# A change to a kernel

A Trainium2 kernel in raw Bass. Each change is traced through the code before it is run; then its result is given, and at the end why.

## The inputs

From the reference program:

~~~python
kernel_name = 'mk_macaron_d2_jaxref_r8_512e28'
~~~

The reference program's inputs, by name, type and shape:

~~~text
L0_attn_x: float32 [2, 512, 256]
L0_attn_Wq: float32 [256, 256]
L0_attn_bq: float32 [256]
L0_attn_Wk: float32 [64, 256]
L0_attn_bk: float32 [64]
L0_attn_Wv: float32 [64, 256]
L0_attn_bv: float32 [64]
L0_attn_Wo: float32 [256, 256]
L0_attn_bo: float32 [256]
L0_ffn_classifier_w: float32 [12, 256]
L0_ffn_e_score_correction_bias: float32 [12]
L0_ffn_gate_w: float32 [8, 128, 256]
L0_ffn_up_w: float32 [8, 128, 256]
L0_ffn_down_w: float32 [8, 256, 128]
L1_attn_W_qkvz: float32 [256, 12288]
L1_attn_W_ba: float32 [256, 64]
L1_attn_conv_weight: float32 [8192, 1, 4]
L1_attn_A_log: float32 [32]
L1_attn_dt_bias: float32 [32]
L1_attn_norm_weight: float32 [128]
L1_attn_W_out: float32 [4096, 256]
L1_ffn_gate_w: float32 [256, 8]
L1_ffn_gate_b: float32 [8]
L1_ffn_fc1_w: float32 [8, 256, 1024]
L1_ffn_fc1_b: float32 [8, 1024]
L1_ffn_fc2_w: float32 [8, 1024, 256]
L1_ffn_fc2_b: float32 [8, 256]
L1_ffn_alpha: float32 [8]
~~~

## The kernel

This version passes the check below. Parts that the changes do not touch are left out, as marked.

~~~python
from contextlib import ExitStack, contextmanager
import numpy as np
import concourse.bass as bass
from concourse import mybir
ALU = mybir.AluOpType
ACT = mybir.ActivationFunctionType
F32 = mybir.dt.float32
U32 = mybir.dt.uint32
BF16 = mybir.dt.bfloat16
AX_X = mybir.AxisListType.X
P = 128
BANK = 512
B, T, D = 2, 512, 256
NTOK = B * T
NT = NTOK // P
KD = D // P
# ... lines 17 to 20 left out
SLOT = 32
# ... lines 22 to 26 left out
C = 64
# ... lines 28 to 31 left out
NBC = NCH * B
BASE = 16
# ... lines 34 to 51 left out
class Model:
    def __init__(self, nc, ctx):
        self.nc = nc
        sb = lambda name, shape: ctx.enter_context(nc.sbuf_tensor(name, shape, F32))
        self.x = sb("x_res", [P, NT, D])
        self.xn = sb("xn", [P, NT, D])
        self.xnT = sb("xnT", [P, KD, NTOK])
# ... lines 59 to 64 left out
class LayerNorm:
    def __init__(self, nc, sem, m):
        self.nc, self.m = nc, m
        self.chain = sem("ln_chain")
# ... lines 69 to 73 left out
    def vector(self, dve):
# ... lines 75 to 85 left out
        for t in range(NT):
            nc.vector.tensor_scalar(m.xn[:, t, :], m.x[:, t, :], m.mv[:, t, 0:1], m.rstd[:, t:t + 1],
                                    ALU.subtract, ALU.mult).then_inc(self.xn_ready, 1)
    def tensor(self, pe, banks):
        m = self.m
        for t in range(NT):
# ... lines 92 to 94 left out
            for k in range(KD):
                last = pe.transpose(banks[t % 2][:, k * P:(k + 1) * P], m.xn[:, t, k * P:(k + 1) * P], m.ident[:])
# ... lines 97 to 133 left out
def moe_zero(nc, m, tag, clsT, bias, gateT, upT, downT, iota_in):
    with ExitStack() as ctx:
        sb = lambda name, shape, dt=F32: ctx.enter_context(nc.sbuf_tensor(f"{tag}_{name}", shape, dt))
        sem = ctx.enter_context(semaphores(nc, tag))
        ps = ctx.enter_context(nc.psum_tensor(f"{tag}_ps", [P, 8, BANK], F32))
# ... lines 139 to 147 left out
        ix = sb("ix", [P, NT, 8], U32)
# ... lines 149 to 153 left out
        down_w = [sb(f"down{s}", [P, D]) for s in range(2)]
# ... lines 155 to 166 left out
        chain_sem = sem("chain")
        H_FREE, Y_FREE, A_FREE = 2, 8, 2
        gate_b, up_b, y_b, r_b = [ps[:, i] for i in (0, 1)], [ps[:, i] for i in (2, 3)], [ps[:, i] for i in (4, 5)], ps[:, 6]
# ... lines 170 to 172 left out
        def _(sp):
# ... lines 174 to 176 left out
            with sp.Fori(0, STEPS) as i:
                for s in range(2):
                    sp.wait_ge(y_ready, i * 8 + (4 * s - 4 + Y_FREE))
                    e = 2 * i + s
                    sp.dma_start(gate_w[s][:], gateT[bass.ds(e, 1)].rearrange("a (k p) i -> p (a k) i", p=P)).then_inc(w_loaded[s], 16)
                    sp.dma_start(up_w[s][:], upT[bass.ds(e, 1)].rearrange("a (k p) i -> p (a k) i", p=P)).then_inc(w_loaded[s], 16)
                    sp.dma_start(down_w[s][:], downT[bass.ds(e, 1)].rearrange("a p d -> p (a d)")).then_inc(w_loaded[s], 16)
        @block.scalar
        def _(act):
            ln.scalar(act, y_b)
# ... lines 187 to 194 left out
        def _(pe):
            pe.sem_inc(y_ready, Y_FREE)
            ln.tensor(pe, y_b)
# ... lines 198 to 213 left out
            def down(i, u):
                pe.wait_ge(h_ready, i * UNITS + (u + 1 + H_FREE))
                for p in range(2):
                    pe.wait_ge(acc_done, i * 2 * UNITS + (2 * u + p - 1 + A_FREE))
                    for q in range(2):
                        last = pe.matmul(y_b[p][:, q * D:(q + 1) * D], h[u % 2][:, (2 * p + q) * P:(2 * p + q + 1) * P],
# ... lines 220 to 228 left out
        def _(dve):
# ... lines 230 to 238 left out
            nc.vector.tensor_tensor(logit[:], lg, wide(red), ALU.subtract).then_inc(shifted, 1)
# ... lines 240 to 248 left out
            for t in range(NT):
                nc.vector.scalar_tensor_tensor(out=m.x[:, t, :], in0=m.xn[:, t, :], scalar=zero_w[:, t:t + 1],
# ... lines 251 to 256 left out
            def accumulate(i, u):
                half = u % 2
                dve.wait_ge(acc_done, i * 2 * UNITS + (2 * u + A_FREE))
                for p in range(2):
                    dve.wait_ge(y_ready, i * 2 * UNITS + (2 * u + p + 1 + Y_FREE))
                    for q in range(2):
                        t = half * HT + 2 * p + q
                        last = nc.vector.scalar_tensor_tensor(
                            out=m.x[:, t, :], in0=y_b[p][:, q * D:(q + 1) * D],
                            scalar=w[:, bass.ds(2 * i + u // 2, 1), t], in1=m.x[:, t, :], op0=ALU.mult, op1=ALU.add)
                    last.then_inc(acc_done, 1)
            with dve.Fori(0, STEPS) as i:
                hidden(i, 0)
                for u in range(1, UNITS):
                    hidden(i, u)
# ... lines 272 to 285 stand in the diff
    ones = np.ones((P, P), np.float32)
    group, expert = r // E1, r % E1
    same = expert[:, None] == expert[None, :]
    groups = (same & (group[:, None] < group[None, :])).astype(np.float32)
    count = (expert[:, None] == np.arange(E1)[None, :]).astype(np.float32)
    e = np.arange(E1)
# ... lines 292 to 300 stand in the diff
        sem = ctx.enter_context(semaphores(nc, tag))
        ps = ctx.enter_context(nc.psum_tensor(f"{tag}_ps", [P, 8, BANK], F32))
        ln = LayerNorm(nc, sem, m)
        gw = sb("gw", [P, KD, E1])
        gbias = sb("gbias", [P, E1])
        alpha_b = sb("alpha_b", [P, E1])
        iota = sb("iota", [P, E1])
        b2 = sb("b2", [E1, D])
        route = sb("route", [P, R_WIDTH])
# ... lines 310 to 313 left out
        ix = sb("ix", [P, NT, 8], U32)
        ixf = sb("ixf", [P, NT, 2])
        hot = sb("hot", [P, 2, NT, E1])
        either = sb("either", [P, NT, E1])
        totals = sb("totals", [P, P])
        over = sb("over", [P, E1, E1 - 1])
        extra = sb("extra", [P, E1])
# ... lines 321 to 333 stand in the diff
        owner = sb("owner", [P, TILES - E1], mybir.dt.int32)
        wt = sb("wt", [P, NT, E1])
        w = sb("w", [P, 2 * NT])
        w1 = sb("w1", [P, E1, KD, F1])
        w2 = sb("w2", [P, E1, NF, D])
        b1 = sb("b1", [P, E1, NF])
        b1_now = [sb(f"b1_now{s}", [P, NF]) for s in range(2)]
        w1_now = sb("w1_now", [P, 2, KD, F1 // 2])
        xs = sb("xs", [P, RING, D])
        ys = sb("ys", [P, 3, D])
        xT = [sb(f"xT{s}", [P, KD, P]) for s in range(2)]
        wT = sb("wT", [E1, NTOK])
        hT = [m.xnT[:, s, :].rearrange("p (f n) -> p f n", f=NF) for s in range(2)]
        gathered = [m.xn, m.xnT[:].rearrange("p k n -> p (k n)").rearrange("p (t d) -> p t d", t=NT)]
# ... lines 348 to 356 left out
        place_ready = sem("place_ready")
# ... lines 358 to 360 left out
        token_ready = sem("token_ready")
        tokens_found = sem("tokens_found")
        tokens_ready = sem("tokens_ready")
        xs_loaded = [sem(f"xs_loaded{n}") for n in range(RING)]
# ... lines 365 to 368 left out
        b2_ready = sem("b2_ready")
        b2_added = sem("b2_added")
# ... lines 371 to 376 left out
        y_copied = sem("y_copied")
        ys_stored = [sem(f"ys_stored{n}") for n in range(3)]
        ys_back = [sem(f"ys_back{t}") for t in range(NT)]
        chain_sem = sem("chain")
        h_b, y_b, r_b, t_b = [ps[:, i] for i in range(4)], [ps[:, i] for i in (4, 5)], ps[:, 6], ps[:, 7]
# ... lines 382 to 384 left out
        tile_rows = lambda rows, n: rows[n * P:(n + 1) * P, :]
        @block.sync
        def _(sp):
# ... lines 388 to 391 left out
            sp.dma_start(route[:], route_in).then_inc(small_loaded, 16)
            sp.dma_start(b2[:], fc2_b).then_inc(small_loaded, 16)
            sp.dma_start(b1[:], fc1_b.rearrange("e p f -> p e f")).then_inc(small_loaded, 16)
            for e in range(E1):
                if e == 1:
                    sp.wait_ge(ln.xn_ready, NT)
# ... lines 398 to 425 stand in the diff
            act.wait_ge(shifted, 1)
            nc.scalar.activation(expd[:], logit[:], ACT.Exp).then_inc(exp_ready, 1)
            act.wait_ge(small_loaded, SMALL)
            act.wait_ge(owner_ready, 1)
            for i in range(TILES):
                bias = b1[:, i, :] if i < E1 else b1_now[i % 2][:]
                if i >= E1:
                    e = nc.scalar.value_load(owner[0:1, i - E1:i - E1 + 1], min_val=0, max_val=E1 - 1)
                    nc.scalar.activation(b1_now[i % 2][:], b1[:, bass.ds(e, 1), :].rearrange("p a f -> p (a f)"),
# ... lines 435 to 438 left out
                for half in range(2):
                    act.wait_ge(fc1_ready, 2 * i + half + 1)
                    for q in range(HT):
                        f = half * HT + q
                        last = nc.scalar.activation(hT[i % 2][:, f, :], h_b[2 * (i % 2) + half][:, q * P:(q + 1) * P], ACT.Gelu,
# ... lines 444 to 449 left out
        def _(pe):
            ln.tensor(pe, y_b)
# ... lines 452 to 456 left out
            last.then_inc(logits_ready, 1)
            pe.wait_ge(hot_ready, 2)
            picks = hot[:].rearrange("p r t e -> p (r t e)")
            pe.matmul(y_b[0][:, 0:P], picks, route[:, R_ONES:R_ONES + P], start=True, stop=True).then_inc(totals_ready, 1)
            pe.matmul(y_b[1][:, 0:P], route[:, R_BEFORE:R_BEFORE + P], picks, start=True, stop=False)
# ... lines 462 to 472 stand in the diff
            expert = {}
            def turn(i):
                pe.wait_ge(xs_loaded[i % RING], 16 * (i // RING + 1))
                if i >= 2:
                    pe.wait_ge(xT_copied, i - 1)
                for k in range(KD):
                    last = pe.transpose(x_b[i % 2][:, k * P:(k + 1) * P], xs[:, i % RING, k * P:(k + 1) * P], m.ident[:])
                last.then_inc(turned, 1)
            def first(i):
# ... lines 482 to 488 left out
                for half in range(2):
# ... lines 490 to 493 left out
                    for q in range(HT):
                        f = half * HT + q
                        for k in range(KD):
                            last = pe.matmul(h_b[2 * (i % 2) + half][:, q * P:(q + 1) * P], of(k, f), xT[i % 2][:, k, :],
                                             start=(k == 0), stop=(k == KD - 1))
                    last.then_inc(fc1_ready, 1)
            def second(i):
                of = (lambda f: w2[:, i, f, :]) if i < E1 else (
                    lambda f: w2[:, bass.ds(expert[i], 1), f, :].rearrange("p a d -> p (a d)"))
                pe.wait_ge(h_ready, 2 * (i + 1))
                if i >= 2:
                    pe.wait_ge(y_copied, i - 1)
                for f in range(NF):
                    last = pe.matmul(y_b[i % 2][:, 0:D], hT[i % 2][:, f, :], of(f), start=(f == 0), stop=(f == NF - 1))
# ... lines 508 to 510 left out
            for i in range(TILES):
                first(i)
                if i + 2 < TILES:
# ... lines 514 to 516 left out
            second(TILES - 1)
            pe.wait_ge(weights_ready, 1)
            pe.wait_ge(xT_copied, TILES)
# ... lines 520 to 523 left out
            for g in range(4):
                pe.wait_ge(wT_copied, g // 2 + 1)
                pe.wait_ge(h_ready, 2 * TILES)
                for q in range(2):
                    t = 2 * g + q
                    last = pe.matmul(h_b[g][:, q * D:(q + 1) * D], wT[:, t * P:(t + 1) * P], b2[:], start=True, stop=True)
                last.then_inc(b2_ready, 1)
        @block.vector
        def _(dve):
# ... lines 533 to 552 left out
            nc.vector.tensor_tensor(logit[:], logit[:], m8[:, :, 0:1].broadcast_to([P, NT, E1]), ALU.subtract).then_inc(shifted, 1)
            dve.wait_ge(totals_ready, 1)
            nc.vector.tensor_copy(totals[:], y_b[0][:, 0:P]).then_inc(totals_copied, 1)
# ... lines 556 to 558 left out
            rank = y_b[1][:, 0:P].rearrange("p (j e) -> p j e", j=2 * NT)
            number = y_b[1][:, P:P + E1]
            every = lambda a: a[:, None, :].broadcast_to([P, 2 * NT, E1])
            picked = hot[:].rearrange("p r t e -> p (r t) e")
            chain(nc.vector.tensor_tensor(over[:], number[:, :, None].broadcast_to([P, E1, E1 - 1]),
                                          route[:, None, R_STEPS:R_STEPS + E1 - 1].broadcast_to([P, E1, E1 - 1]), ALU.is_gt))
            chain(nc.vector.tensor_reduce(extra[:], over[:], AX_X, ALU.add))
            chain(nc.vector.tensor_tensor(lower[:], route[:, R_LOWER:R_LOWER + E1 * E1].rearrange("p (a b) -> p a b", a=E1),
# ... lines 567 to 570 left out
            chain(nc.vector.tensor_reduce(rank_f[:], held[:], AX_X, ALU.add))
            chain(nc.vector.tensor_tensor(above[:], each(rank_f), route[:, None, R_STEPS:R_STEPS + E1 - 1].broadcast_to([P, 2 * NT, E1 - 1]),
                                          ALU.is_ge))
            chain(nc.vector.tensor_reduce(tier[:], above[:], AX_X, ALU.add))
            chain(nc.vector.scalar_tensor_tensor(out=slot[:], in0=tier[:], scalar=-float(P), in1=rank_f[:], op0=ALU.mult, op1=ALU.add))
            chain(nc.vector.tensor_tensor(held[:], picked, every(first_extra), ALU.mult))
            chain(nc.vector.tensor_reduce(held_first[:], held[:], AX_X, ALU.add))
            by_pick = lambda a: a[:].rearrange("p (r t) -> p r t", r=2)
            chosen = ixf[:].rearrange("p t r -> p r t")
            chain(nc.vector.scalar_tensor_tensor(out=held_first[:], in0=held_first[:], scalar=float(E1 - 1), in1=tier[:], op0=ALU.add, op1=ALU.add))
            chain(nc.vector.tensor_tensor(by_pick(held_first), by_pick(held_first), chosen, ALU.subtract))
            chain(nc.vector.scalar_tensor_tensor(out=held_first[:], in0=tier[:], scalar=0.0, in1=held_first[:], op0=ALU.is_gt, op1=ALU.mult))
            chain(nc.vector.tensor_tensor(by_pick(tile_f), by_pick(held_first), chosen, ALU.add))
            over_tiles = lambda a: a[:, :, None].broadcast_to([P, 2 * NT, TILES])
            chain(nc.vector.tensor_tensor(in_tile[:], over_tiles(tile_f),
# ... lines 586 to 604 stand in the diff
            chain(nc.vector.reciprocal(red[:], red[:]))
            chain(nc.vector.scalar_tensor_tensor(out=expd[:], in0=expd[:], scalar=0.5, in1=wide(red), op0=ALU.mult, op1=ALU.mult))
            nc.vector.tensor_tensor(wt[:], expd[:], row(alpha_b), ALU.mult).then_inc(weights_ready, 1)
            dve.wait_ge(weights_ready, 1)
            for r in range(2):
                chain(nc.vector.tensor_tensor(held[:, r * NT:(r + 1) * NT, :], hot[:, r], wt[:], ALU.mult))
            chain(nc.vector.tensor_reduce(w[:], held[:], AX_X, ALU.add))
            def copy_x(i):
# ... lines 613 to 615 left out
                nc.vector.tensor_copy(xT[i % 2][:].rearrange("p k n -> p (k n)"), x_b[i % 2][:, 0:D]).then_inc(xT_copied, 1)
            def copy_w1(i):
# ... lines 618 to 622 left out
                for half in range(2):
                    if i > E1:
                        dve.wait_ge(fc1_ready, 2 * (i - 1) + half + 1)
                    nc.vector.tensor_copy(w1_now[:, half], w1[:, bass.ds(e, 1), :, half * F1 // 2:(half + 1) * F1 // 2]
                                          .rearrange("p a k f -> p (a k) f")).then_inc(w1_copied, 1)
            def copy_y(i):
                dve.wait_ge(y_ready, i + 1)
                if i >= 3:
                    dve.wait_ge(ys_stored[i % 3], 16 * (i // 3))
                nc.vector.tensor_copy(ys[:, i % 3, :], y_b[i % 2][:, 0:D]).then_inc(y_copied, 1)
            copy_x(0)
            copy_x(1)
            for i in range(TILES):
                if i + 2 < TILES:
                    copy_x(i + 2)
                if i >= 1:
                    copy_y(i - 1)
# ... lines 640 to 650 stand in the diff
                    j = r * NT + t
                    chain(nc.vector.scalar_tensor_tensor(out=m.x[:, t, :], in0=gathered[r][:, t, :], scalar=w[:, j:j + 1],
                                                         in1=m.x[:, t, :], op0=ALU.mult, op1=ALU.add))
_CONSTS = {}
def host_constants():
    eye = np.eye(P, dtype=np.float32)
    iota = np.broadcast_to(np.arange(16, dtype=np.float32), (P, 16))
    r = np.arange(P)
    causal = np.where(r[:, None] >= r[None, :], 0.0, -2.0 ** 100).astype(np.float32)
    inv = (np.float32(10000.0) ** (-2.0 * np.arange(HD // 2, dtype=np.float32) / HD)).astype(np.float32)
    theta = np.arange(T, dtype=np.float32)[:, None] * inv[None, :]
    both = (np.cos(theta) + np.sin(theta)).astype(np.float32)
    both = np.concatenate([both, both], axis=1).T
    slot = np.zeros((SLOT, T), np.float32)
    slot[:HD] = both
    slot[HD] = 1.0
    rope = np.tile(slot, (HKV, 1))
# ... lines 668 to 671 left out
    tri = up.astype(np.float32)
    ones = np.ones((P, P), np.float32)
    last = (same & (t[:, None] == C - 1)).astype(np.float32)
    last0 = np.zeros((P, P), np.float32)
    last0[C - 1] = 1.0
    last1 = np.zeros((P, P), np.float32)
    last1[P - 1] = 1.0
    cap = np.where(up, CLIP, -1e4).astype(np.float32)
    masks = []
    for size in (2 * BASE, 4 * BASE):
# ... lines 682 to 684 left out
        masks.append((off | (eye > 0)).astype(np.float32))
    table = np.concatenate([eye, causal, tri, ones, last, last0, last1], axis=1)
    stacked = lambda full: np.concatenate([full[0:C, 0:C], full[C:P, C:P]], axis=0)
    eye16 = np.tile(np.eye(BASE, dtype=np.float32).reshape(1, BASE * BASE), (P, 1))
    compact = np.concatenate([stacked(a) for a in [eye, cap, tri - eye] + masks], axis=1)
    return {"c_table": np.ascontiguousarray(table), "c_iota": np.ascontiguousarray(iota), "c_rope": np.ascontiguousarray(rope),
            "c_compact": np.ascontiguousarray(compact), "c_eye16": eye16, "c_route": route_constants()}
# ... lines 692 to 705 left out
def attention(nc, m, tag, WqT, bq, WkT, bk, WvT, bv, WoT, bo, table, rope_in):
    with ExitStack() as ctx:
        sb = lambda name, shape, dt=F32: ctx.enter_context(nc.sbuf_tensor(f"{tag}_{name}", shape, dt))
        ps = ctx.enter_context(nc.psum_tensor(f"{tag}_ps", [P, 8, BANK], F32))
        qT = sb("qT", [P, REP, NTOK])
        kT = sb("kT", [P, NTOK])
        v = sb("v", [P, NT, HKV, SLOT])
        wo = sb("wo", [P, KD, D])
        bo_b = sb("bo_b", [P, D])
        mask = sb("mask", [P, P], BF16)
        ident = sb("ident", [P, P], BF16)
        with ExitStack() as ctx2:
# ... lines 718 to 720 left out
            wq_in = sb2("wq_in", [P, KD, D])
# ... lines 722 to 754 left out
            def _(pool):
# ... lines 756 to 769 left out
                nc.gpsimd.tensor_scalar(rope_q[:], rope[:], float(HD) ** -0.5, None, ALU.mult).then_inc(padded, 1)
# ... lines 771 to 813 left out
        with ExitStack() as ctx2:
# ... lines 815 to 820 left out
            zeroed, s_ready, max_ready, turned, q_ready, sT_ready, e_ready, p_ready, pv_ready, y_copied, y_turned, rden_ready, y_done = (
                sem(n) for n in ("zeroed", "s_ready", "max_ready", "turned", "q_ready", "sT_ready", "e_ready", "p_ready", "pv_ready",
                                 "y_copied", "y_turned", "rden_ready", "y_done"))
            block = ctx2.enter_context(nc.Block())
            y_b, aux = ps[:, 6], ps[:, 7]
# ... lines 826 to 828 left out
            slot = lambda place: ps[:, 2 * (place % 3):2 * (place % 3) + 2]
# ... lines 830 to 838 left out
            def _(pe):
# ... lines 840 to 842 left out
                def rows_of_scores(n):
                    pair, b, r, gp, t = item(n)
                    slot_free(rows_place(n))
                    for i in range(2):
                        rows = slice((2 * gp + i) * SLOT, (2 * gp + i + 1) * SLOT)
                        pe.matmul(slot(rows_place(n))[:, i, 0:(t + 1) * P], qT[rows, r, b * T + t * P:b * T + (t + 1) * P],
                                  kT[rows, b * T:b * T + (t + 1) * P], start=True, stop=False)
                    for i in range(2):
                        mm = pe.matmul(slot(rows_place(n))[:, i, t * P:(t + 1) * P], ident[:], mask[:], start=False, stop=True)
                    mm.then_inc(s_ready, 1)
                def keys_of_scores(n):
# ... lines 854 to 857 left out
                    for i in range(2):
                        rows = slice((2 * gp + i) * SLOT, (2 * gp + i + 1) * SLOT)
                        mm = pe.matmul(slot(keys_place(n))[:, i, 0:T - j * P], kT[rows, b * T + j * P:b * T + (j + 1) * P],
                                       qT[rows, r, b * T + j * P:(b + 1) * T], start=True, stop=True)
                    mm.then_inc(sT_ready, 1)
                def values(n):
                    pair, b, r, gp, j = item(n)
                    pe.wait_ge(p_ready, n + 1)
                    if n % (2 * HT) == 0 and pair:
                        pe.wait_ge(y_copied, pair)
                    for i in range(2):
                        g = 2 * gp + i
                        mm = pe.matmul(y_b[g * SLOT:(g + 1) * SLOT, j * P:T], v[:, b * HT + j, g, :], pT[n % PT_BUFS][:, i, 0:T - j * P],
# ... lines 871 to 881 left out
                def turn_y(pair):
                    pe.wait_ge(y_copied, pair + 1)
# ... lines 884 to 906 left out
            def _(act):
                def copy_y(pair):
# ... lines 909 to 911 left out
                    nc.scalar.activation(y_sb[pair % 2][:], y_b, ACT.Copy).then_inc(y_copied, 1)
                for n in range(ITEMS):
# ... lines 914 to 917 left out
                    nc.scalar.activation(pT[n % PT_BUFS][:, :, 0:T - j * P], slot(keys_place(n))[:, :, 0:T - j * P],
# ... lines 919 to 932 left out
            def _(dve):
                def maximum(n):
                    pair, b, r, gp, t = item(n)
                    dve.wait_ge(s_ready, n + 1)
                    nc.vector.tensor_reduce(neg_max[pair % 2][:, t, 2 * gp:2 * gp + 2, HD], slot(rows_place(n))[:, :, 0:(t + 1) * P],
# ... lines 938 to 943 left out
                def normalise(pair):
# ... lines 945 to 948 left out
                    y = m.xn[:, b * HT:(b + 1) * HT, :].rearrange("p t (g r d) -> p t g r d", g=HKV, r=REP)[:, :, :, r, :]
# ... lines 950 to 964 left out
        with ExitStack() as ctx2:
# ... lines 966 to 970 left out
            def _(pe):
                def turn(t):
                    if t >= 2:
                        pe.wait_ge(t_copied, t - 1)
                    for k in range(KD):
                        mm = pe.transpose(ps[:, 2 + t % 2, k * P:(k + 1) * P], m.xn[:, t, k * P:(k + 1) * P], m.ident[:])
                    mm.then_inc(t_ready, 1)
                turn(0)
                for t in range(NT):
# ... lines 980 to 984 left out
                    for k in range(KD):
                        mm = pe.matmul(ps[:, t % 2, 0:D], m.xnT[:, k, t * P:(t + 1) * P], wo[:, k, :], start=(k == 0), stop=(k == KD - 1))
# ... lines 987 to 995 left out
            def _(dve):
                nc.vector.tensor_tensor(m.x[:], m.x[:], bo_b[:, None, :].broadcast_to([P, NT, D]), ALU.add).then_inc(biased, 1)
                dve.wait_ge(biased, 1)
                for t in range(NT):
                    dve.wait_ge(o_ready, t + 1)
                    nc.vector.tensor_tensor(m.x[:, t, :], m.x[:, t, :], ps[:, t % 2, 0:D], ALU.add).then_inc(added, 1)
KINDS = 8
(K_BETA, K_NBETA, K_CUM, K_NGE, K_GE, K_KD, K_GL) = range(7)
def delta_gates(nc, m, tag, W_ba, A_log, dt_bias, table, cf, cum_rows):
    with ExitStack() as ctx:
        sb = lambda name, shape, dt=F32: ctx.enter_context(nc.sbuf_tensor(f"{tag}_{name}", shape, dt))
        sem = ctx.enter_context(semaphores(nc, tag))
        ps = ctx.enter_context(nc.psum_tensor(f"{tag}_ps", [P, 8, BANK], F32))
        ln = LayerNorm(nc, sem, m)
        wba = sb("wba", [P, KD, HK * 2 * GRP])
        tri, last, last0, last1 = (sb(n, [P, P]) for n in ("tri", "last", "last0", "last1"))
# ... lines 1012 to 1022 left out
        def _(sp):
# ... lines 1024 to 1031 left out
            for part in range(2):
                heads = slice(part * HK // 2, (part + 1) * HK // 2)
                for h in range(GRP):
                    sp.dma_start(cum_rows[h, heads].rearrange("k n t -> (k n) t"), by_row[:, part, h * C:(h + 1) * C]).then_inc(stored, 16)
            sp.wait_ge(stored, 16 * 2 * GRP)
        @block.tensor
        def _(pe):
# ... lines 1039 to 1055 left out
            for part in range(2):
                mm = pe.transpose(ps[:, 6, part * P:(part + 1) * P], cum_t[:, part * P:(part + 1) * P], m.ident[:])
# ... lines 1058 to 1074 left out
        def _(dve):
# ... lines 1076 to 1079 left out
            for h in range(GRP):
                for j in range(2):
                    src = ps[h * C:(h + 1) * C, j, :].rearrange("p (n k v) -> p k n v", k=HK, v=2 * GRP)
                    rows, cols = slice(h * C, (h + 1) * C), slice(8 * j, 8 * j + 8)
                    chain(nc.vector.tensor_copy(braw[rows, :, cols], src[:, :, :, h]))
                    chain(nc.vector.tensor_tensor(z[rows, :, cols], src[:, :, :, GRP + h],
                                                  dt[rows, :, None].broadcast_to([C, HK, 8]), ALU.add))
# ... lines 1087 to 1202 left out
def delta_net(nc, m, tag, W_qkvz, W_ba, conv_w, A_log, dt_bias, norm_w, W_out, table, compact, eye16_in):
    with ExitStack() as ctx:
# ... lines 1205 to 1209 left out
        sb = lambda name, shape, dt=F32: ctx.enter_context(nc.sbuf_tensor(f"{tag}_{name}", shape, dt))
        sem = ctx.enter_context(semaphores(nc, tag))
        ps = ctx.enter_context(nc.psum_tensor(f"{tag}_ps", [P, 8, BANK], F32))
# ... lines 1213 to 1227 left out
        ones = sb("ones", [P, 1])
# ... lines 1229 to 1236 left out
        two = lambda name: [sb(f"{name}{s}", [P, B, C]) for s in range(2)]
# ... lines 1238 to 1273 left out
        def wait(eng, name, count):
            if not (isinstance(count, int) and count <= 0):
                eng.wait_ge(s_[name], count + FREE)
# ... lines 1277 to 1289 left out
        part = lambda b: slice(b * P, (b + 1) * P)
# ... lines 1291 to 1293 left out
        whole = lambda t, b, c: t[:, b, c].rearrange("p h n -> p (h n)")
        @block.sync
        def _(sp):
# ... lines 1297 to 1313 left out
            def step(i, name, j, *a):
# ... lines 1315 to 1323 left out
                elif name == "spread":
                    wait(sp, "C_e", kh * 4 + 4)
                    for h in range(GRP):
                        for t in range(QUARTERS):
                            rows = slice(h * C + t * BASE, h * C + (t + 1) * BASE)
                            sp.dma_start(blocks_dram[h, t].rearrange("n r s -> r n s"),
                                         ge[f][rows, :, t * BASE:(t + 1) * BASE]).then_inc(ge_stored, 16)
# ... lines 1331 to 1334 left out
                elif name == "gather":
# ... lines 1336 to 1340 left out
                    for h in range(GRP):
                        for t in range(QUARTERS):
                            rows = slice(h * C + t * BASE, h * C + (t + 1) * BASE)
# ... lines 1344 to 1351 left out
        def _(pe):
            so_far = {"turn": 0, "gram": 0, "proj": 0, "turn_out": 0, "project_out": 0}
            last_proj = {"A": 0, "C": 0}
            def step(i, name, j, *a):
# ... lines 1356 to 1381 left out
                elif name == "norms":
# ... lines 1383 to 1392 left out
                    for c in range(NCH):
                        n = c * B + b
                        for h in range(GRP):
                            mm = pe.matmul(bB[h * C:(h + 1) * C, u * NBC + n:u * NBC + n + 1],
                                           sq[:, u, b, c * C:(c + 1) * C], ones[:], start=True, stop=True)
                    if b == B - 1:
                        mm.then_inc(s_["sq_sum" if u else "ss_r"], 1)
                elif name == "turn":
# ... lines 1401 to 1406 left out
                    for b in range(B):
                        pe.transpose(bA[:, part(b)], k_twice(f, b, c), m.ident[:])
                    for b in range(B):
                        mm = pe.transpose(bA[:, part(2 + b)], whole(vv[f], b, c), m.ident[:])
                    mm.then_inc(s_["A_r"], 1)
                elif name == "gram":
# ... lines 1413 to 1418 left out
                    for n in range(2 * B):
                        mm = pe.matmul(bC[:, part(n)], k_twice(f, n % B, c + n // B), q_and_k(f, n % B, c + n // B), start=True, stop=True)
# ... lines 1421 to 1453 left out
                elif name == "read_state":
                    c, = a
                    if c:
                        f = j % 2
                        wait(pe, "S_r", stateful(i, j, c))
                        for b in range(B):
                            for h in range(GRP):
                                mm = pe.matmul(bank[0][half(h), part(b)], qkk[f][:, b, c, 1], state[:, b, h, :], start=True, stop=True)
                        mm.then_inc(s_["PK_r"], 1)
                        for b in range(B):
                            for h in range(GRP):
                                mm = pe.matmul(bank[1][half(h), part(2 + b)], qkk[f][:, b, c, 0], state[:, b, h, :], start=True, stop=True)
                        mm.then_inc(s_["PQ_r"], 1)
                elif name == "new_values":
# ... lines 1468 to 1475 left out
                    for b in range(B):
                        for h in range(GRP):
                            mm = pe.matmul(bF[half(h), part(b)], winv[c % 4][half(h), b, :], right[half(h), b, :], start=True, stop=True)
                    mm.then_inc(s_["V_r"], 1)
                elif name == "update":
# ... lines 1481 to 1483 left out
                    if c < NCH - 1:
                        if c:
                            wait(pe, "qs_r", stateful(i, j, c))
                        for b in range(B):
                            for h in range(GRP):
                                rows = slice(h * C, (h + 1) * C)
                                mm = pe.matmul(bank[h][:, part(b)], kdk[c % 4][rows, b, :], vp[rows, b, :], start=True, stop=True)
                        mm.then_inc(s_["SP_r"], 1)
                    for b in range(B):
                        for h in range(GRP):
                            mm = pe.matmul(bF[half(h), part(2 + b)], of_chunk(intra[f], c)[half(h), b, :], vp[half(h), b, :],
                                           start=True, stop=True)
                    mm.then_inc(s_["I_r"], 1)
                elif name == "turn_out":
# ... lines 1498 to 1503 left out
                    for k in range(4):
                        mm = pe.transpose(bB[:, part(k)], o[j % 2][:, 2 * n + k // B, k % B, :], m.ident[:])
# ... lines 1506 to 1525 left out
        def _(act):
            copy = lambda out, in_, **kw: nc.scalar.activation(out, in_, ACT.Copy, **kw)
            def step(i, name, j, *a):
# ... lines 1529 to 1575 left out
                elif name == "turn":
# ... lines 1577 to 1582 left out
                    for b in range(B):
                        copy(kdk[c % 4][:, b, :], bA[:, part(b)], scale=col(cf[f], K_KD, c, b))
                    for b in range(B):
                        last = copy(vt[c % 4][:, b, :], bA[:, part(2 + b)], scale=col(cf[f], C_KNORM, c, b))
# ... lines 1587 to 1600 left out
                elif name == "read_state":
                    c, = a
                    if c:
                        wait(act, "PQ_r", stateful(i, j, c))
                        wait(act, "of_r", chunk(i, j, c))
                        for b in range(B):
                            last = copy(qs[:, b, :], bank[1][:, part(2 + b)], scale=col(cf[f], K_GE, c, b))
                        last.then_inc(s_["qs_r"], 1)
                elif name == "new_values":
# ... lines 1610 to 1613 left out
                    for b in range(B):
                        last = copy(vp[:, b, :], bF[:, part(b)], scale=col(cf[f], C_BETA2, c, b))
# ... lines 1616 to 1642 left out
        def _(pool):
            def step(i, name, j, *a):
# ... lines 1645 to 1649 left out
                elif name == "shares":
                    wait(pool, "cf_r", kh + 1)
                    wait(pool, "st_r", kh + 1)
                    for n in range(2):
                        rows = slice(n * NBC // 2, (n + 1) * NBC // 2)
                        shares = cf[f][:, C_NBETA2, rows][:, :, None].broadcast_to([P, NBC // 2, C])
                        nc.gpsimd.tensor_tensor(nbs[:, rows], nbs[:, rows], shares, ALU.mult).then_inc(s_["EN_r"], 1)
# ... lines 1657 to 1671 left out
            nc.gpsimd.memset(ones[:], 1.0).then_inc(pad, 1)
# ... lines 1673 to 1675 left out
        def _(dve):
# ... lines 1677 to 1682 left out
            def chain(i, j, instruction):
                link(instruction)
                chained(i)
# ... lines 1686 to 1688 left out
            def step(i, name, j, *a):
# ... lines 1690 to 1710 left out
                elif name == "norms" and a == (1, B - 1):
                    wait(dve, "sq_sum", kh + 1)
                    nc.vector.tensor_scalar(cf[f][:, C_QEPS, :], bB[:, NBC:2 * NBC], 1e-6, float(DK) * 1e-6, ALU.add,
                                            ALU.mult).then_inc(s_["qm_r"], 1)
                elif name == "coefs":
# ... lines 1716 to 1718 left out
                    nc.vector.tensor_copy(cf[f][:, 0:KINDS, :], coef[:, bass.ds(kh, 1)].rearrange("p a k n -> p (a k) n"))
# ... lines 1720 to 1724 left out
                elif name == "rows":
                    dve.wait_ge(row_loaded, kh * 32 + 32)
                    wait(dve, "E_x", kh)
                    nc.vector.tensor_tensor(x0[:], x0[:], down_head(coef[:, kh, K_CUM, :]), ALU.subtract).then_inc(s_["row_r"], 1)
# ... lines 1729 to 1743 left out
                elif name == "base":
                    stage, = a
                    rows = BASE - 2
                    bounds = [rows, rows - 3, rows - 7, rows - 11, 0]
                    made = [kh * (2 * rows) + (1 + 2 * (rows - bounds[stage]) if stage else 0)]
# ... lines 1749 to 1783 left out
                elif name == "read_state":
                    c, = a
                    if c:
# ... lines 1787 to 1789 left out
                        for b in range(B):
                            last = nc.vector.scalar_tensor_tensor(out=wv[:, b, :], in0=bank[0][:, part(b)], scalar=col(cf[f], K_NGE, c, b),
# ... lines 1792 to 1829 left out
                    xs = m.x[:].rearrange("p (b t) d -> p b t d", b=B)[:, q, n, :]
                    nc.vector.tensor_tensor(xs, xs, projected, ALU.add).then_inc(s_["y_done"], 1)
            start_counts(dve, dve_sems)
            dve.wait_ge(const_loaded, 16 * CONSTS)
            run(dve, step)
def build(nc, a, out, stages=range(6)):
# ... lines 1836 to 1842 stand in the diff
            elif s == 1:
                attention(nc, m, "at", a["WqT"], a["bq"], a["WkT"], a["bk"], a["WvT"], a["bv"], a["WoT"], a["bo"],
                          a["c_table"], a["c_rope"])
            elif s in (3, 5):
                moe_gelu(nc, m, f"g{s}", a["gate"], a["gate_b"], a["fc1"], a["fc1_b"], a["fc2"], a["fc2_b"], a["alpha"],
                         a["c_iota"], a["c_route"], xn_rows, ys_rows)
# ... lines 1849 to 1852 left out
def layouts(i):
    turned = lambda w: np.ascontiguousarray(np.swapaxes(w, -1, -2))
# ... lines 1855 to 1857 left out
    out = {
# ... lines 1859 to 1862 left out
        "W_qkvz": i["L1_attn_W_qkvz"], "W_ba": i["L1_attn_W_ba"], "conv": np.concatenate([qk, vv], axis=2),
# ... lines 1864 to 1870 left out
    return {k: np.ascontiguousarray(v) for k, v in out.items()}
def kernel(**inputs):
# ... lines 1873 to 1876 left out
    for name, a in layouts(inputs).items():
        arrays[f"in_{name}_dram"] = a
        args[name] = nc.dram_tensor(f"in_{name}_dram", a.shape, mybir.dt.from_np(a.dtype), kind="ExternalInput").ap()
    out = nc.dram_tensor("out_0_dram", (B, T, D), F32, kind="ExternalOutput").ap()
    build(nc, args, out)
    return run_bass_kernel_spmd(nc, [arrays], core_ids=[0]).results[0]["out_0_dram"]
~~~

## The check

Each version is built for the chip and then run in the instruction-level simulator with its race detector on. The run must end, and the outputs must be finite and agree with the reference within bounds. A version can fail by a data race, a semaphore race, a deadlock, NaN or inf, wrong values, a read of memory that it has not written, or a refusal by the build. The simulator fills memory that was never written with NaN and refuses most reads of bytes that still belong to an earlier tile.

## Change 1, to the kernel above

~~~diff
--- before.py
+++ after.py
@@ -272,14 +272,15 @@
                     accumulate(i, u - 1)
                 accumulate(i, UNITS - 1)
 TILES = E1 + NTOK * 2 // P - 1
-SLOTS = TILES * P
 RING = 6
 (R_BEFORE, R_ONES, R_GROUP) = (0, P, 2 * P)
 R_STEPS = 3 * P + E1
 R_LOWER, R_INDEX = R_STEPS + E1 - 1, R_STEPS + E1 - 1 + E1 * E1
 R_SLOT = R_INDEX + TILES
 R_PART, R_TILE = R_SLOT + P, R_SLOT + P + 1
-R_WIDTH = R_TILE + 2 * NT
+R_BACK = R_TILE + 2 * NT
+R_WIDTH = R_BACK + 2 * NT
+SPARE = 2 * NTOK
 def route_constants():
     r = np.arange(P)
     before = (r[:, None] < r[None, :]).astype(np.float32)
@@ -292,9 +293,10 @@
     lower = (e[None, :] < e[:, None]).reshape(-1)
     rows = np.concatenate([P * np.arange(1, E1), lower, np.arange(TILES), r]).astype(np.float32)
     tile = np.tile(P * np.arange(NT), 2).astype(np.float32)
+    back = (SPARE - NTOK * (np.arange(2 * NT) // NT)).astype(np.float32)
     spread = lambda a: np.broadcast_to(a, (P, len(a)))
     part = r[:, None].astype(np.float32)
-    return np.ascontiguousarray(np.concatenate([before, ones, groups, count, spread(rows), part, spread(tile)], axis=1))
+    return np.ascontiguousarray(np.concatenate([before, ones, groups, count, spread(rows), part, spread(tile), spread(back)], axis=1))
 def moe_gelu(nc, m, tag, gate, gate_bias, fc1, fc1_b, fc2, fc2_b, alpha, iota_in, route_in, xn_rows, ys_rows):
     with ExitStack() as ctx:
         sb = lambda name, shape, dt=F32: ctx.enter_context(nc.sbuf_tensor(f"{tag}_{name}", shape, dt))
@@ -321,13 +323,14 @@
         lower = sb("lower", [P, E1, E1])
         first_extra = sb("first_extra", [P, E1])
         held = sb("held", [P, 2 * NT, E1])
-        rank_f, tier, slot, held_first, tile_f, place_f = (sb(n, [P, 2 * NT]) for n in (
-            "rank_f", "tier", "slot", "held_first", "tile_f", "place_f"))
+        rank_f, tier, slot, held_first, tile_f = (sb(n, [P, 2 * NT]) for n in (
+            "rank_f", "tier", "slot", "held_first", "tile_f"))
         above = sb("above", [P, 2 * NT, E1 - 1])
-        place_u = sb("place_u", [P, 2 * NT], U32)
+        place_f = sb("place_f", [P, TILES])
+        place_u = sb("place_u", [P, TILES], U32)
         in_slot = sb("in_slot", [P, 2 * NT, P], BF16)
         in_tile = sb("in_tile", [P, 2 * NT, TILES])
-        token = sb("token", [P, 2 * NT, 2, TILES], BF16)
+        token = sb("token", [P, 2 * NT, 3, TILES], BF16)
         token_u = sb("token_u", [P, TILES], U32)
         passed = sb("passed", [P, TILES - E1, E1 - 1])
         owner_f = sb("owner_f", [P, TILES - E1])
@@ -398,28 +401,34 @@
                     sp.dma_start(xn_rows.rearrange("(t p) d -> p t d", p=P), m.xn[:]).then_inc(xn_stored, 16)
                 sp.dma_start(w1[:, e], fc1[e].rearrange("(k p) f -> p k f", p=P)).then_inc(w_loaded[e], 16)
                 sp.dma_start(w2[:, e], fc2[e].rearrange("(f p) d -> p f d", p=P)).then_inc(w_loaded[e], 16)
-            for i in range(TILES):
-                sp.wait_ge(y_copied, i + 1)
-                sp.dma_start(tile_rows(ys_rows, i), ys[:, i % 3, :]).then_inc(ys_stored[i % 3], 16)
+            sp.wait_ge(y_copied, TILES)
             for n in range(3):
                 sp.wait_ge(ys_stored[n], 16 * ((TILES - n + 2) // 3))
+            for t in range(NT):
+                for r in range(2):
+                    sp.dma_start(gathered[r][:, t, :], tile_rows(ys_rows, r * NT + t)).then_inc(ys_back[t], 16)
         @block.gpsimd
         def _(pool):
             pool.wait_ge(xn_stored, 16)
             pool.wait_ge(tokens_ready, 1)
-            for i in range(TILES):
+            def fetch(i):
                 if i >= RING:
                     pool.wait_ge(turned, i - RING + 1)
                 nc.gpsimd.indirect_dma_start(xs[:, i % RING, :], None, xn_rows,
                                              bass.IndirectOffsetOnAxis(ap=token_u[:, i:i + 1], axis=0)).then_inc(xs_loaded[i % RING], 16)
+            def put_back(i):
+                pool.wait_ge(y_copied, i + 1)
+                if i >= 1:
+                    pool.wait_ge(ys_stored[(i - 1) % 3], 16 * ((i + 2) // 3))
+                nc.gpsimd.indirect_dma_start(ys_rows, bass.IndirectOffsetOnAxis(ap=place_u[:, i:i + 1], axis=0),
+                                             ys[:, i % 3, :], None).then_inc(ys_stored[i % 3], 16)
+            for i in range(RING):
+                fetch(i)
             pool.wait_ge(place_ready, 1)
-            for n in range(3):
-                pool.wait_ge(ys_stored[n], 16 * ((TILES - n + 2) // 3))
-            for t in range(NT):
-                for r in range(2):
-                    j = r * NT + t
-                    nc.gpsimd.indirect_dma_start(gathered[r][:, t, :], None, ys_rows,
-                                                 bass.IndirectOffsetOnAxis(ap=place_u[:, j:j + 1], axis=0)).then_inc(ys_back[t], 16)
+            for i in range(TILES):
+                if i + RING < TILES:
+                    fetch(i + RING)
+                put_back(i)
         @block.scalar
         def _(act):
             ln.scalar(act, y_b)
@@ -462,11 +471,11 @@
             pe.wait_ge(totals_copied, 1)
             pe.matmul(y_b[1][:, 0:P], totals[:], route[:, R_GROUP:R_GROUP + P], start=False, stop=True)
             pe.matmul(y_b[1][:, P:P + E1], totals[:], route[:, R_GROUP + P:R_GROUP + P + E1], start=True, stop=True).then_inc(ranks_ready, 1)
-            pe.wait_ge(token_ready, 2)
+            pe.wait_ge(token_ready, 3)
             for j in range(2 * NT):
                 if j % 4 == 0:
                     pe.wait_ge(in_slot_ready, j // 4 + 1)
-                last = pe.matmul(y_b[0][:, 0:2 * TILES], in_slot[:, j, :], token[:, j].rearrange("p a n -> p (a n)"),
+                last = pe.matmul(y_b[0][:, 0:3 * TILES], in_slot[:, j, :], token[:, j].rearrange("p a n -> p (a n)"),
                                  start=(j == 0), stop=(j == 2 * NT - 1))
             last.then_inc(tokens_found, 1)
             pe.wait_ge(owner_ready, 1)
@@ -586,19 +595,21 @@
                                           route[:, None, R_INDEX:R_INDEX + TILES].broadcast_to([P, 2 * NT, TILES]), ALU.is_equal))
             nc.vector.tensor_scalar(token[:, :, 0, :], in_tile[:], route[:, R_PART:R_PART + 1], None, ALU.mult).then_inc(token_ready, 1)
             nc.vector.tensor_tensor(token[:, :, 1, :], in_tile[:], over_tiles(route[:, R_TILE:R_TILE + 2 * NT]), ALU.mult).then_inc(token_ready, 1)
+            nc.vector.tensor_tensor(token[:, :, 2, :], in_tile[:], over_tiles(route[:, R_BACK:R_BACK + 2 * NT]), ALU.mult).then_inc(token_ready, 1)
             for q in range(4):
                 four = slice(4 * q, 4 * q + 4)
                 nc.vector.tensor_tensor(in_slot[:, four, :], slot[:, four, None].broadcast_to([P, 4, P]),
                                         route[:, None, R_SLOT:R_SLOT + P].broadcast_to([P, 4, P]), ALU.is_equal).then_inc(in_slot_ready, 1)
-            chain(nc.vector.scalar_tensor_tensor(out=place_f[:], in0=tile_f[:], scalar=float(P), in1=slot[:], op0=ALU.mult, op1=ALU.add))
-            nc.vector.tensor_copy(place_u[:], place_f[:]).then_inc(place_ready, 1)
             dve.wait_ge(tokens_found, 1)
-            chain(nc.vector.tensor_copy(in_tile[:, 0:2, :], y_b[0][:, 0:2 * TILES].rearrange("p (a n) -> p a n", a=2)))
+            chain(nc.vector.tensor_copy(in_tile[:, 0:3, :], y_b[0][:, 0:3 * TILES].rearrange("p (a n) -> p a n", a=3)))
             nc.vector.tensor_tensor(token_u[:], in_tile[:, 0, :], in_tile[:, 1, :], ALU.add).then_inc(tokens_ready, 1)
             chain(nc.vector.tensor_tensor(passed[:], first_extra[:, None, 1:E1].broadcast_to([P, TILES - E1, E1 - 1]),
                                           route[:, R_INDEX:R_INDEX + TILES - E1, None].broadcast_to([P, TILES - E1, E1 - 1]), ALU.is_le))
             chain(nc.vector.tensor_reduce(owner_f[:], passed[:], AX_X, ALU.add))
             nc.vector.tensor_copy(owner[:], owner_f[:]).then_inc(owner_ready, 1)
+            chain(nc.vector.scalar_tensor_tensor(out=place_f[:], in0=in_tile[:, 0, :], scalar=float(SPARE), in1=in_tile[:, 1, :],
+                                                 op0=ALU.add, op1=ALU.add))
+            nc.vector.tensor_tensor(place_u[:], place_f[:], in_tile[:, 2, :], ALU.subtract).then_inc(place_ready, 1)
             dve.wait_ge(exp_ready, 1)
             chain(nc.vector.tensor_tensor(expd[:], expd[:], either[:], ALU.mult))
             chain(nc.vector.tensor_reduce(red[:], expd[:], AX_X, ALU.add))
@@ -640,11 +651,11 @@
                 if E1 <= i + 1 < TILES:
                     copy_w1(i + 1)
             copy_y(TILES - 1)
+            for g in range(4):
+                dve.wait_ge(b2_ready, g + 1)
+                two = m.x[:, 2 * g:2 * g + 2, :].rearrange("p t d -> p (t d)")
+                nc.vector.tensor_tensor(two, two, h_b[g], ALU.add).then_inc(b2_added, 1)
             for t in range(NT):
-                if t % 2 == 0:
-                    dve.wait_ge(b2_ready, t // 2 + 1)
-                    two = m.x[:, t:t + 2, :].rearrange("p t d -> p (t d)")
-                    nc.vector.tensor_tensor(two, two, h_b[t // 2], ALU.add).then_inc(b2_added, 1)
                 dve.wait_ge(b2_added, t // 2 + 1)
                 dve.wait_ge(ys_back[t], 32)
                 for r in range(2):
@@ -1836,7 +1847,7 @@
     with ExitStack() as ctx:
         m = Model(nc, ctx)
         load_inputs(nc, m, a["x"], const(a["c_table"], C_EYE))
-        xn_rows, ys_rows = (nc.dram_tensor(f"{n}_rows", (rows, D), F32).ap() for n, rows in (("xn", NTOK), ("ys", SLOTS)))
+        xn_rows, ys_rows = (nc.dram_tensor(f"{n}_rows", (rows, D), F32).ap() for n, rows in (("xn", NTOK), ("ys", SPARE + P)))
         for s in stages:
             if s in (0, 2):
                 moe_zero(nc, m, f"f{s}", a["clsT"], a["cbias"], a["gateT"], a["upT"], a["downT"], a["c_iota"])
~~~

### Trace

1. Hunks in order.
   - Constants: SLOTS goes. R_BACK, a wider R_WIDTH and SPARE = 2048 come; `back` is appended to the route table.
   - Allocations: place_f and place_u become [P, TILES]; token gets a third plane.
   - SP: the ys stores go. SP now waits y_copied and ys_stored, then loads `gathered` with plain DMAs.
   - Pool: fetch(i) is split out. put_back(i) scatters ys into ys_rows through place_u; the old gathers go.
   - PE: token_ready is 3 and the matmul is 3*TILES wide into y_b[0].
   - DVE routing: third token plane, a three-plane copy into in_tile, place computed after owner.
   - DVE tail: all four b2 additions come before the ys additions.
   - build: ys_rows has SPARE + P rows.

2. Sizes. picks is hot flattened to 2*NT*E1 columns and writes `y_b[0][:, 0:P]` as its partitions, so 16*E1 = 128 and E1 = 8. TILES = 8 + 16 - 1 = 23. The route columns are 128+128+128+8, then 7+64+23+128, 1, 16 and 16. R_STEPS = 392, R_LOWER = 399, R_INDEX = 463, R_SLOT = 486, R_PART = 614, R_TILE = 615, R_BACK = 631, R_WIDTH = 647. The table has 392+222+1+16+16 = 647 columns, in that order. `spread(back)` is last, as R_BACK requires. SPARE is set before route_constants can be called.

3. Space. Token grows 16*23*2 = 736 bytes, route 64, place_f and place_u 28 each: about 0.9 KiB per partition. The large tensors are x, xn, xnT 24 KiB, w1 and w2 64 KiB each (F1 = 1024 from NF = 8), w1_now 8, xs 6, wT 4, in_slot 4, ys 3, route 2.5 and smaller ones, near 190 KiB against about 208 usable. No total near the limit appears, although some allocations are left out.

4. Are the scatter indices right? The third plane is in_tile * back, with back = 2048 for j = 0..7 and 1024 for j = 8..15, following j = r*NT + t. Both are powers of two, exact in bf16; part (0..127) and tile (0..896 in steps of 128) are also exact. The matmul is one-hot over in_slot, so slot s of tile n receives part, tile offset and back of its one pick. Place = tile + 2048 + part - back. For token 5, r=0: 5 + 2048 - 2048 = 5. For token 1023, r=1: 1023 + 2048 - 1024 = 2047. SP reads `tile_rows(ys_rows, r * NT + t)`, row r*1024 + t*128 + p. The layouts agree, and every row 0..2047 has exactly one pick.

5. What does an empty slot give? Part, tile and back are all zero, so place = 2048, inside 2176 rows. Several empty partitions of one scatter then name row 2048 together. The Trainium skill's DMA page says of a repeated scatter index that one writer's data lands, and asks for unique indices. Here row 2048 is never read: the last SP read ends at row 2047. The values stay finite too, since an empty slot has token_u = 0 and gathers token 0. The repetition cannot alter an output; whether the detector reports duplicates inside one DMA is not shown, and it remains a residual risk.

6. Do different scatters race on row 2048, or on ys_rows as a whole? put_back(i) waits `ys_stored[(i - 1) % 3]` at 16*((i+2)//3). For i=1: index 0, 16. i=3: index 2, 16. i=4: index 0, 32, which put_back(0) and (3) give. i=22: index 0, 16*8 = 128, from tiles 0,3,...,21. Each scatter therefore starts after the previous one landed. The full increment is the completion that the DMA page relies on.

7. ys reuse: copy_y(i) waits ys_stored[i%3] >= 16*(i//3). For i=3: slot 0, 16, from put_back(0). For i=22: slot 1, 112, from tiles 1,4,...,19, seven stores. The semaphore has at most one increment batch outstanding, so no other increment fills the wait.

8. Can the Pool order hang? Pool fetches 0..5 and waits place_ready, which DVE raises before copy_x(0). DVE up to there needs totals_ready, ranks and tokens_found, not Pool. Trip i=0: fetch(6) waits turned >= 1, satisfied by turn(0) alone; put_back(0) waits y_copied 1. PE reaches second(0) after first(1) and turn(3) at most, and tile 3 is prefetched. Middle, i=10: fetch(16) needs turned 11; put_back(10) needs second(10), whose predecessors use tiles to 13, all fetched. DVE's copy_y(10) needs put_back(7), which precedes on Pool and needs only y_copied 8. Last: i=17 is the first trip without a fetch; i=22 waits y_copied 23, raised by the final copy_y. No cycle closes.

9. SP: `sp.wait_ge(y_copied, TILES)`, then ys_stored at 128, 128, 112; tiles of residue 2 are 2,...,20, seven. All match. The loads overwrite m.xn and m.xnT. Is hT, which lives in m.xnT, still read? y_copied 23 follows y_ready 23, hence second(22) finished. The earlier DMA that reads m.xn into xn_rows is complete because Pool waited xn_stored before its first fetch, and the chain xs_loaded, PE, DVE carries that to SP. Later PE work reads wt, wT and b2, not these. Each ys_back[t] gets two DMAs, 32, and the wait is for 32, the full total.

10. Matmul and PSUM. 69 fp32 columns fit in y_b[0]. PE has passed totals_copied, so DVE's read of that bank is over. DVE reads it again after tokens_found. second(0) writes y_b[0] only after owner_ready, which DVE raises after the chained copy. During the token matmuls DVE reads y_b[1] at most, another bank. Token slices start at multiples of 138 bytes, element-aligned for bf16.

11. in_tile is overwritten in planes 0..2 after tokens_found; PE raised that after token_ready 3, whose third increment follows the new read of in_tile. So the WAR is ordered. place_f reads planes 0 and 1 after the chained copy; place_u reads plane 2 and the chained place_f. Intermediates reach 3071, exact in fp32. The U32 destination takes an exact integer, and token_u is formed the same way from fp32 sums. These DVE operands are all SBUF from partition 0, so the engine's cross-quadrant warning does not arise.

12. Tail. For g=0..3 DVE waits b2_ready g+1 and adds h_b[g], 512 columns, to x tiles 2g and 2g+1. PE may still fill h_b[g+1], a different bank. Then t=0 waits b2_added 1 and t=7 waits 4; four increments exist. The two r additions to one tile are chained. Lines 520-523 and the wT copy are left out but not altered.

13. Removed names: SLOTS and the old tile-based place lose their printed users. Any use in left-out lines cannot be checked. The SP no longer stores ys, so its per-tile y_copied waits move to Pool, one per put_back.

14. Weighing: no certain fault appears. The riskiest new access is the scatter with repeated row 2048; `pool.wait_ge(ys_stored[(i - 1) % 3], 16 * ((i + 2) // 3))` orders the scatters, and the reads stop at row 2047. If it failed, a race report on that row would be the likeliest form. The forecast is a pass.

Verdict before the run: it passes the check (chance of passing: 86 in 100).

### Result

The version passed the check. It also gave the right result on a Trainium2 chip.

## Why change 1 passed

A near version failed with a data race:

~~~text
RaceCondition: Single-core race (core 0)
WRITE(ys_rows) without proper synchronization with prior op WRITE(ys_rows) that updates g3_ys_stored1 to 64, but this WRITE only waited on g3_ys_stored1 >= 48. Both are SDMA packets (numbered per (queue, engine) ring, over the whole run, in the order their producers registered them): prior is packets on SWDGE queue 0 (qPoolDynamic) engines 0,1,2,3,4,5,6,7,8,9,10,11,12,13,14,15 (#27 on engine 0); current is packets on SWDGE queue 0 (qPoolDynamic) engines 8,9,10,11,12,13,14,15 (#31 on engine 0): the two DMAs spray these bytes over their engines differently (or the simulator does not know which e [cut]
[cut]
~~~

From that version to this one:

~~~diff
--- before.py
+++ after.py
@@ -419,4 +419,6 @@
             def put_back(i):
                 pool.wait_ge(y_copied, i + 1)
+                if i >= 1:
+                    pool.wait_ge(ys_stored[(i - 1) % 3], 16 * ((i + 2) // 3))
                 nc.gpsimd.indirect_dma_start(ys_rows, bass.IndirectOffsetOnAxis(ap=place_u[:, i:i + 1], axis=0),
                                              ys[:, i % 3, :], None).then_inc(ys_stored[i % 3], 16)
@@ -602,11 +604,11 @@
             chain(nc.vector.tensor_copy(in_tile[:, 0:3, :], y_b[0][:, 0:3 * TILES].rearrange("p (a n) -> p a n", a=3)))
             nc.vector.tensor_tensor(token_u[:], in_tile[:, 0, :], in_tile[:, 1, :], ALU.add).then_inc(tokens_ready, 1)
-            chain(nc.vector.scalar_tensor_tensor(out=place_f[:], in0=in_tile[:, 0, :], scalar=float(SPARE), in1=in_tile[:, 1, :],
-                                                 op0=ALU.add, op1=ALU.add))
-            nc.vector.tensor_tensor(place_u[:], place_f[:], in_tile[:, 2, :], ALU.subtract).then_inc(place_ready, 1)
             chain(nc.vector.tensor_tensor(passed[:], first_extra[:, None, 1:E1].broadcast_to([P, TILES - E1, E1 - 1]),
                                           route[:, R_INDEX:R_INDEX + TILES - E1, None].broadcast_to([P, TILES - E1, E1 - 1]), ALU.is_le))
             chain(nc.vector.tensor_reduce(owner_f[:], passed[:], AX_X, ALU.add))
             nc.vector.tensor_copy(owner[:], owner_f[:]).then_inc(owner_ready, 1)
+            chain(nc.vector.scalar_tensor_tensor(out=place_f[:], in0=in_tile[:, 0, :], scalar=float(SPARE), in1=in_tile[:, 1, :],
+                                                 op0=ALU.add, op1=ALU.add))
+            nc.vector.tensor_tensor(place_u[:], place_f[:], in_tile[:, 2, :], ALU.subtract).then_inc(place_ready, 1)
             dve.wait_ge(exp_ready, 1)
             chain(nc.vector.tensor_tensor(expd[:], expd[:], either[:], ALU.mult))
~~~

The riskiest place is `put_back`. An empty slot has three zero planes, so its place is 0 + 2048 + 0 - 0 = 2048. Different scatters can therefore write row 2048, and tile scatters are separate DMAs. By the Trainium skill's DMA page, issue on one queue does not order the writes of two DMAs; only the full completion count does.

The line that keeps this right is `pool.wait_ge(ys_stored[(i - 1) % 3], 16 * ((i + 2) // 3))`. Without it, `put_back` learns of older stores only through `y_copied`: `copy_y(10)` had waited `ys_stored[1]` at 48. In the message the prior write takes `g3_ys_stored1` to 64, the fourth store on index 1, i = 10. The later write knew only 48, so it is likely `put_back(11)` or `put_back(12)`. The new wait at i = 11 asks index 1 for 16 * (13 // 3) = 64, the missing value. The message names only `ys_rows`; that the shared bytes are row 2048 is likely, since real picks take distinct rows 0 to 2047.

The values hold because SP reads `tile_rows(ys_rows, r * NT + t)`, which ends at row 2047, after `ys_stored` reaches 128, 128 and 112. Row 2048 is never read.

The trace in hindsight. The forecast was right. Steps 5 and 6 decided it: several scatters name row 2048, and each waits for the one before. The message of the near version confirms step 6, since the missing value is the one that its formula gives.

Step 3 is false in "about 0.9 KiB": 736 + 64 + 28 + 28 is 856 bytes, 0.84 KiB. The conclusion stands.

Step 8 is false in "needs only y_copied 8": `put_back(7)` also waits `ys_stored[0]` at 16 * (9 // 3) = 48, which `put_back(6)`, earlier on Pool, completes. No cycle follows from it. Step 8 also takes the order of `turn` and `second` from left-out lines; step 3's total is a guess for the unprinted buffers.

The result settles step 5's doubt for this run: repeats of row 2048 inside one scatter drew no report, and the chip result was right.

To carry over. When plain per-tile stores become indirect scatters that send unused slots to a spare row, check whether two scatters can name that row, and that each waits for the full completion count of the one before; the same queue does not order their writes.
